# A change to a kernel

A Trainium2 kernel in raw Bass. Each change is traced through the code before it is run; then its result is given, and at the end why.

## The inputs

The reference program's inputs, by name, type and shape:

~~~text
L0_attn_x: float32 [4, 512, 256]
L0_attn_Wq: float32 [256, 256]
L0_attn_Wk: float32 [256, 16]
L0_attn_Wv: float32 [256, 16]
L0_attn_Wo: float32 [256, 256]
L0_ffn_gate_w: float32 [8, 256]
L0_ffn_gate_bias: float32 [8]
L0_ffn_shared_gw: float32 [704, 256]
L0_ffn_shared_dw: float32 [256, 352]
L0_ffn_up_w: float32 [8, 352, 256]
L0_ffn_down_w: float32 [8, 256, 176]
L1_attn_in_proj_w: float32 [1280, 256]
L1_attn_dt_in_proj_w: float32 [128, 256]
L1_attn_dt_proj_w: float32 [512, 128]
L1_attn_dt_proj_b: float32 [512]
L1_attn_conv_w: float32 [512, 4]
L1_attn_conv_b: float32 [512]
L1_attn_A_log: float32 [512, 16]
L1_attn_D: float32 [512]
L1_attn_out_proj_w: float32 [256, 512]
L1_ffn_gate_w: float32 [64, 256]
L1_ffn_gu_w: float32 [64, 128, 256]
L1_ffn_dp_w: float32 [64, 256, 64]
L1_ffn_sh_gate_w: float32 [64, 256]
L1_ffn_sh_up_w: float32 [64, 256]
L1_ffn_sh_down_w: float32 [256, 64]
L1_ffn_sh_gate1_w: float32 [1, 256]
~~~

## The kernel

This version passes the check below. Parts that the changes do not touch are left out, as marked.

~~~python
from contextlib import ExitStack
import concourse.bass as bass
from concourse import mybir
P = 128
ALU = mybir.AluOpType
ACT = mybir.ActivationFunctionType
AX = mybir.AxisListType
F32 = mybir.dt.float32
F32R = mybir.dt.float32r
BF16 = mybir.dt.bfloat16
U32 = mybir.dt.uint32
NEG = -1.0e30
TAKEN = -3.0e38
RING = 2
WSLOTS = 4
DECAYS = 4
def split_rows(tile, rows, expert_rows, experts):
    lo, hi = tile * P, tile * P + P
    cut = next((e * expert_rows for e in range(1, experts + 1) if lo < e * expert_rows < hi), lo + 64)
    return [(0, cut - lo, min(lo // expert_rows, experts)), (cut - lo, P, min(cut // expert_rows, experts))]
def macaron_kernel(nc, a, out):
    NBATCH, SEQ, C = a["L0_attn_x"].shape
    KT = C // P
    NT = SEQ // P
# ... lines 25 to 27 left out
    HD = a["L0_attn_Wk"].shape[1]
    SCALE = float(HD) ** -0.5
    HPT = P // HD
    E0, G0ROWS, _ = a["L0_ffn_up_w"].shape
    H0 = G0ROWS // 2
    HS = a["L0_ffn_shared_dw"].shape[1]
    TOP0 = 2
    ROWS0 = E0 * H0 + HS
    TILES0 = -(-ROWS0 // P)
    E1, G1ROWS, _ = a["L1_ffn_gu_w"].shape
    H1 = G1ROWS // 2
    PAIRS = E1 // 2
    TILES1 = PAIRS + 1
    R0, R1 = E0 + 1, E1 + 1
    DI, NST = a["L1_attn_A_log"].shape
# ... lines 43 to 46 left out
    OZ, OX, OB, OC = 0, DI, 2 * DI, 2 * DI + DXB
    WIN = OC + DI
    TAPS = a["L1_attn_conv_w"].shape[1]
    REC = 2 * KT * P + C
    assert (SEQ, C, KT, NT, HD, NST, JT, REP, H1, TOP0) == (512, 256, 2, 4, 16, 16, 4, 4, 64, 2)
    with ExitStack() as ctx:
        def sb(name, shape, dt=F32):
            return ctx.enter_context(nc.sbuf_tensor(name, shape, dt))
        def sem(name):
            return ctx.enter_context(nc.semaphore(name))
        wrec0 = nc.dram_tensor("wrec0", (TILES0, P, 2 * REC), F32, kind="Internal").ap()
        wrec1 = nc.dram_tensor("wrec1", (TILES1, P, 2 * REC), F32, kind="Internal").ap()
# ... lines 59 to 64 left out
        wslot = sb("wslot", [P, WSLOTS, 2, REC], F32R)
        iwh = sb("iwh", [P, RING, SEQ], F32R)
        iwl = sb("iwl", [P, RING, SEQ], F32R)
# ... lines 68 to 81 left out
        ident = sb("ident", [P, P])
# ... lines 83 to 85 left out
        zerob = sb("zerob", [P, SEQ], BF16)
# ... lines 87 to 95 left out
        lg = sb("lg", [P, NT, R1])
        ex = sb("ex", [P, NT, R1])
        mk = sb("mk", [P, NT, R1])
        wr = sb("wr", [P, NT, R1])
# ... lines 100 to 112 left out
        wts = [sq[:, c, 1, :] for c in range(RING)]
# ... lines 114 to 137 left out
        osb, o = region(o, NT, C)
# ... lines 139 to 162 left out
        ps = ctx.enter_context(nc.psum_tensor("ps", [P, 8, SEQ], F32))
# ... lines 164 to 193 left out
        logits_ready = sem("logits_ready")
        route_dve = sem("route_dve")
        route_exp = sem("route_exp")
        route_ready = sem("route_ready")
        route_turned = sem("route_turned")
        route_kept = sem("route_kept")
        route_stored = sem("route_stored")
        wrec_in = [sem(f"wrec_in{i}") for i in range(WSLOTS)]
        wbc_in = [sem(f"wbc_in{i}") for i in range(RING)]
        gate_ready = sem("gate_ready")
        up_ready = sem("up_ready")
        silu_done = sem("silu_done")
        prod_done = sem("prod_done")
        weighted = sem("weighted")
        hid_hi = sem("hid_hi")
        hid_lo = sem("hid_lo")
        down_done = sem("down_done")
        ffn_out = sem("ffn_out")
        x_updated = sem("x_updated")
        qkv_ready = sem("qkv_ready")
        q_kept = sem("q_kept")
        k_kept = sem("k_kept")
        v_kept = sem("v_kept")
        score_ready = sem("score_ready")
        max_found = sem("max_found")
        negmax = sem("negmax")
        prob_ready = sem("prob_ready")
        prob_turned = sem("prob_turned")
        probT_kept = sem("probT_kept")
        pv_done = sem("pv_done")
        inv_ready = sem("inv_ready")
        o_normed = sem("o_normed")
        o_turned = sem("o_turned")
        o_kept = sem("o_kept")
# ... lines 228 to 258 left out
        past_sp, past_pool, past_pe, past_dve = (sem(f"past_{e}") for e in ("sp", "pool", "pe", "dve"))
# ... lines 260 to 264 left out
        F0A, ATT, F0B, F1A, SSM, F1B = range(6)
        ROUTED = {F0A: 0, F0B: 1, F1A: 2, F1B: 3}
        TILES = {F0A: TILES0, F0B: TILES0, F1A: TILES1, F1B: TILES1}
        FFNS = [F0A, F0B, F1A, F1B]
        PAIRS_OF = NBATCH // 2
# ... lines 270 to 272 left out
        def tiles_before(layer, pr):
            return sum(PAIRS_OF * TILES[f] for f in FFNS if f < layer) + pr * TILES[layer]
        def slot_uses(layer, s):
            return len([t for t in range(TILES[layer]) if t % WSLOTS == s])
        def slot_count(layer, pr, s):
            return sum(PAIRS_OF * slot_uses(f, s) for f in FFNS if f < layer) + pr * slot_uses(layer, s)
        def ring_uses(layer, s):
            return len([t for t in range(TILES[layer]) if t % RING == s])
        def ring_count(layer, pr, s):
            return sum(PAIRS_OF * ring_uses(f, s) for f in FFNS if f < layer) + pr * ring_uses(layer, s)
        def dve_route_before(layer, chunk):
            n = 0
            for f in FFNS:
                if f < layer:
                    n = n + NBATCH * (D0 if f in (F0A, F0B) else D1)
            return n + chunk * (D0 if layer in (F0A, F0B) else D1)
        def ROUTED_EXP(layer, chunk):
            return ROUTED[layer] * NBATCH + chunk
        def x_before(layer):
            return KT * NBATCH * (layer + (JT - 1 if layer > SSM else 0))
# ... lines 293 to 297 left out
        NPREP = TILES0 + 1
        EPB = PAIRS // NBATCH
        def weight_pieces(g):
            if g == TILES0:
                return [(0, H1, a["L1_ffn_sh_gate_w"], a["L1_ffn_sh_up_w"], a["L1_ffn_sh_down_w"])]
            found, r, end = [], g * P, min(g * P + P, ROWS0)
            up, down = a["L0_ffn_up_w"], a["L0_ffn_down_w"]
            shared, sdown = a["L0_ffn_shared_gw"], a["L0_ffn_shared_dw"]
            while r < end:
                e = min(r // H0, E0)
                i = r - e * H0
                m = min((H0 if e < E0 else HS) - i, end - r)
                if e < E0:
                    w = up[e, i:i + m, :], up[e, H0 + i:H0 + i + m, :], down[e, :, i:i + m]
# ... lines 312 to 316 left out
        def padding(g):
            return {TILES0 - 1: ROWS0 - P * (TILES0 - 1), NPREP - 1: H1}.get(g, P)
# ... lines 319 to 321 left out
        def _(sp):
# ... lines 323 to 329 left out
            sp.dma_start(st_g0[0:E0, :], a["L0_ffn_gate_w"]).then_inc(w_loaded, 16)
            sp.dma_start(st_g1[0:E1, :], a["L1_ffn_gate_w"]).then_inc(w_loaded, 16)
            sp.dma_start(st_g1[E1:R1, :], a["L1_ffn_sh_gate1_w"]).then_inc(w_loaded, 16)
            def store_record(g):
                sp.wait_ge(rec_lo, g + 1 + RING)
                dst = wrec0[g] if g < TILES0 else wrec1[PAIRS]
                sp.dma_start(dst, wslot[:, g % WSLOTS, :, :].rearrange("p h w -> p (h w)").bitcast(F32)
                             ).then_inc(rec_stored[g % WSLOTS], 16)
            for g in range(NPREP):
# ... lines 339 to 341 left out
                for first, end, gate, up, down in weight_pieces(g):
                    dst = stage[:, s, 2, :].rearrange("p (k r) -> p k r", k=KT)[:, :, first:end]
                    sp.dma_start(stage[first:end, s, 0, :], gate).then_inc(stage_loaded[s], 16)
                    sp.dma_start(stage[first:end, s, 1, :], up).then_inc(stage_loaded[s], 16)
                    sp.dma_start(dst, down.rearrange("(k p) r -> p k r", p=P)).then_inc(stage_loaded[s], 16)
                if g >= WSLOTS:
                    store_record(g - WSLOTS)
            for g in range(NPREP - WSLOTS, NPREP):
                store_record(g)
            for s in range(WSLOTS):
                sp.wait_ge(rec_stored[s], 16 * len(range(s, NPREP, WSLOTS)))
            sp.sem_inc(route_stored, 16)
            for s in range(WSLOTS):
                sp.sem_inc(e_stored[s], 16)
            def route_out(layer, c, chunk, routed):
                sp.wait_ge(route_kept, routed + 1)
                sp.sem_inc(past_sp, 1)
                rows = R0 if layer in (F0A, F0B) else R1
                sp.dma_start(route_t.rearrange("r (b s) -> r b s", s=SEQ)[0:rows, chunk, :],
# ... lines 361 to 394 stand in the diff
                    for u in range(WSLOTS):
                        E = WSLOTS * h + u
                        sp.wait_ge(e_turned, E + 1)
                        sp.sem_inc(past_sp, 1)
                        for q in range(2):
                            e = bass.ds(2 * E + q, 1)
                            rows = slice(q * H1, q * H1 + H1)
                            sp.dma_start(estage[rows, u, 0, :], gu[e, 0:H1, :].rearrange("e i c -> (e i) c")).then_inc(e_loaded[u], 16)
                            sp.dma_start(estage[rows, u, 1, :], gu[e, H1:2 * H1, :].rearrange("e i c -> (e i) c")).then_inc(e_loaded[u], 16)
                            sp.dma_start(estage[:, u, 2, :].rearrange("p (k r) -> p k r", k=KT)[:, :, rows],
                                         dp[e, :, :].rearrange("e (k p) r -> p (e k) r", p=P)).then_inc(e_loaded[u], 16)
                    for u in range(WSLOTS):
                        E = WSLOTS * h + u
                        sp.wait_ge(e_lo, E + 2)
                        sp.sem_inc(past_sp, 1)
                        sp.dma_start(wrec1[bass.ds(E, 1), :, :].rearrange("t p w -> (t p) w"),
                                     wslot[:, u, :, :].rearrange("p h w -> p (h w)").bitcast(F32)).then_inc(e_stored[u], 16)
                for u in range(WSLOTS):
                    sp.wait_ge(e_stored[u], 16 * (PAIRS // WSLOTS) + 16)
            def ssm():
                def move_b(b, j):
                    rows = slice(2 * NST * j, 2 * NST * (j + 1))
                    sp.dma_start(bqh[:, j, :].bitcast(F32), bh_all[rows, b, :].bitcast(F32)).then_inc(bq_in[j], 16)
                    sp.dma_start(bql[:, j, :].bitcast(F32), bl_all[rows, b, :].bitcast(F32)).then_inc(bq_in[j], 16)
# ... lines 419 to 422 left out
                with sp.Fori(0, NBATCH - 1) as b:
                    for j in range(JT):
                        sp.wait_ge(bx_done, STEPS * b + NST * (j + 1) + RING)
                        sp.sem_inc(past_sp, 1)
                        move_b(b + 1, j)
            ffn(F0A)
            expert_records()
            ffn(F0B)
# ... lines 431 to 438 left out
        def turned_groups():
            groups = []
            for b in range(NBATCH):
                half = (xnat if b < 2 else xnat2).rearrange("p (t c) -> p t c", c=C)
                for k in range(KT):
                    srcs = [(half[:, (NT * b + i) % 8, k * P:k * P + P], i * P) for i in range(NT)]
# ... lines 445 to 467 left out
            for st, gw, n in ((st_g0, gw0, E0), (st_g1, gw1, R1)):
# ... lines 469 to 481 left out
        def _(pool):
            done = [0]
            def link(ins):
                done[0] += 1
                ins.then_inc(consts, 1)
                pool.wait_ge(consts, done[0])
# ... lines 488 to 519 left out
            for g in (TILES0 - 1, NPREP - 1):
# ... lines 521 to 525 left out
                pool.wait_ge(padded, 1 if g < TILES0 else 3)
                pool.memset(stage[:, s, 2, :].rearrange("p (k r) -> p k r", k=KT)[:, :, r:P], 0.0).then_inc(padded, 1)
            pool.sem_inc(weighted, RING)
            pool.sem_inc(y_added, RING)
            pool.sem_inc(y_gated, 1)
            def weigh(q, c, r):
                pool.wait_ge(prod_done, q + 1 + RING)
                pool.wait_ge(hid_lo, q + 1)
                pool.tensor_tensor(iw[:, c, :], prod[:, c, :], wbc[:, r, c, :], ALU.mult).then_inc(weighted, 1)
            def tile(layer, pr, t, r, nth, base):
                pool.wait_ge(wbc_in[r], 32 * (ring_count(layer, pr, r) + nth + 1))
                for c in range(2):
                    weigh(2 * (base + t) + c, c, r)
            def ffn(layer):
                n = TILES[layer]
                with pool.Fori(0, PAIRS_OF) as pr:
                    base = tiles_before(layer, pr)
                    with pool.Fori(0, n // RING) as i:
                        for u in range(RING):
                            tile(layer, pr, RING * i + u, u, i, base)
                    for t in range(n // RING * RING, n):
                        tile(layer, pr, t, t % RING, t // RING, base)
            def ssm():
# ... lines 549 to 560 left out
                with pool.Fori(0, NBATCH) as b:
# ... lines 562 to 574 left out
            ffn(F0A)
            ffn(F0B)
# ... lines 577 to 580 left out
        def _(pe):
            pe.wait_ge(consts, NCONST)
            for n, (srcs, rows, _) in enumerate(TURNED):
# ... lines 584 to 589 left out
                for src, at in srcs:
                    last = pe.transpose(ps[:, 4 + n % RING, at:at + rows], src, ident[0:rows, 0:rows])
                last.then_inc(m_turned, 1)
            for g in range(NPREP):
                s, bank = g % WSLOTS, 2 * (g % RING)
                pe.wait_ge(stage_loaded[s], stage_count(g))
                if padding(g) < P:
                    pe.wait_ge(padded, 2 if g < TILES0 else 4)
                pe.wait_ge(rec_lo, g + 1)
                for w in range(2):
                    for k in range(KT):
                        pe.transpose(ps[:, bank, (2 * k + w) * P:(2 * k + w + 1) * P], stage[:, s, w, k * P:k * P + P], ident[:])
                for k in range(KT):
                    last = pe.transpose(ps[:, bank + 1, k * P:k * P + P], stage[:, s, 2, k * P:k * P + P], ident[:])
                last.then_inc(rec_turned, 1)
            pe.sem_inc(down_done, RING)
            pe.sem_inc(e_turned, WSLOTS)
            pe.sem_inc(c_spread, RING)
            pe.sem_inc(route_turned, 1)
            pe.sem_inc(prob_turned, RING)
            pe.sem_inc(pv_done, RING)
            def product(bank, pairs, start=True, stop=True):
                for n, (w, v) in enumerate(pairs):
                    last = pe.matmul(bank, w, v, start=start and n == 0, stop=stop and n == len(pairs) - 1)
                return last
            def normalise(layer, b, c, x_count):
                R = layer * NBATCH + b
                pe.wait_ge(x_updated, x_count + 1)
                product(ps[:, 4 + c, :], [(ones[:], xT[:, k, b, :]) for k in range(KT)]).then_inc(mean_ready, 1)
                return R
            def variance(R, c):
                pe.wait_ge(squared, R + 1)
                product(ps[:, 6 + c, :], [(ones[:], sq[:, c, k, :]) for k in range(KT)]).then_inc(var_ready, 1)
            def route(layer, R, c, routed):
                gw, E = (gw0, E0) if layer in (F0A, F0B) else (gw1, R1)
                pe.wait_ge(xn_ready, KT * (R + 1))
                for i in range(NT):
                    last = product(ps[:, 4 + c, i * E:i * E + E],
                                   [(xn[:, c, k, i * P:i * P + P], gw[:, k, :]) for k in range(KT)])
                last.then_inc(logits_ready, 1)
            def route_turn(layer, c, routed):
# ... lines 631 to 637 stand in the diff
                for w, bank, free, ready in ((0, 4 + c, silu_done, gate_ready), (1, 6 + c, prod_done, up_ready)):
                    if w:
                        pe.wait_ge(prod_done, q + 1)
                    pairs = []
                    for k in range(KT):
                        at = slice((2 * k + w) * P, (2 * k + w + 1) * P)
# ... lines 644 to 656 stand in the diff
                with pe.Fori(0, PAIRS_OF) as pr:
                    base = tiles_before(layer, pr)
                    Rs = [normalise(layer, 2 * pr + c, c, x_before(layer)) for c in range(2)]
                    for c in range(2):
# ... lines 661 to 674 stand in the diff
                    def both(t, s, sprev, nth):
                        pe.wait_ge(wrec_in[s], 16 * (slot_count(layer, pr, s) + nth + 1))
# ... lines 677 to 695 stand in the diff
                    variance(R, 0)
                    pe.wait_ge(xn_ready, KT * (R + 1))
                    pe.wait_ge(e_lo, EPB * b + 1)
                    for m in range(KT):
                        product(ps[:, m, :], [(wq[:, k, m * P:m * P + P], xn[:, 0, k, :]) for k in range(KT)]).then_inc(qkv_ready, 1)
                    product(ps[:, 2, :], [(wk[:, k, :, :].rearrange("p m d -> p (m d)"), xn[:, 0, k, :]) for k in range(KT)]).then_inc(qkv_ready, 1)
                    for i in range(NT):
                        last = product(ps[:, 3, i * HD:i * HD + HD],
                                       [(xn[:, 0, k, i * P:i * P + P], wv[:, k, :]) for k in range(KT)])
                    last.then_inc(qkv_ready, 1)
                    pe.wait_ge(q_kept, KT * (b + 1))
                    pe.wait_ge(k_kept, HPT * (b + 1))
                    pe.wait_ge(v_kept, b + 1)
                    def scores(u):
                        U = NU * b + u
                        pe.wait_ge(prob_ready, U + 1)
                        for i, h, at, n in UNITS[u]:
                            pe.matmul(ps[:, 4 + u % RING, at * P:(at + n) * P], qT[:, h // HPT, i * P:i * P + P],
                                      kpad[:, h % HPT, 0:n * P], start=True, stop=False)
                            last = pe.matmul(ps[:, 4 + u % RING, (at + n - 1) * P:(at + n) * P], identb[:], maskb[:],
                                             start=False, stop=True)
                        last.then_inc(score_ready, 1)
                    def turn(u):
# ... lines 719 to 721 left out
                        for m in range(NT):
                            last = pe.transpose(ps[:, 6 + u % RING, m * P:m * P + P], prob[:, u % RING, m * P:m * P + P], ident[:])
                        last.then_inc(prob_turned, 1)
                    def values(u):
                        U = NU * b + u
                        pe.wait_ge(probT_kept, U + 1 + RING)
                        for i, h, at, n in UNITS[u]:
                            col = (i % 2) * C + h * HD
                            last = product(ps[:, 2 + i // 2, col:col + HD],
                                           [(probT[:, u % RING, (at + m) * P:(at + m + 1) * P], vt[:, m, :]) for m in range(n)])
                        last.then_inc(pv_done, 1)
                    def turn_experts(i):
# ... lines 734 to 736 left out
                        for w in range(2):
                            for k in range(KT):
                                pe.transpose(ps[:, 0, (2 * k + w) * P:(2 * k + w + 1) * P], estage[:, s, w, k * P:k * P + P], ident[:])
                        for k in range(KT):
                            last = pe.transpose(ps[:, 1, k * P:k * P + P], estage[:, s, 2, k * P:k * P + P], ident[:])
                        last.then_inc(e_turned, 1)
# ... lines 743 to 752 left out
                    for m in range(KT):
                        for i in range(NT):
                            last = pe.transpose(ps[:, 4 + m, i * P:i * P + P], osb[:, i, m * P:m * P + P], ident[:])
                        last.then_inc(o_turned, 1)
                    pe.wait_ge(o_kept, KT * (b + 1))
                    for k in range(KT):
                        last = product(ps[:, 6 + k, :], [(wo[:, m, k * P:k * P + P], oT[:, m, :]) for m in range(KT)])
                    last.then_inc(attn_out, 1)
            def ssm():
                for b in range(0, NBATCH, 2):
                    if b:
                        pe.wait_ge(centred, KT * (SSM * NBATCH + b))
                    Rs = [normalise(SSM, b + c, c, x_before(SSM)) for c in range(2)]
# ... lines 766 to 769 left out
                for b in range(NBATCH):
# ... lines 771 to 774 left out
                    product(ps[:, (2 * b) % 4, :], [(w_in[:, k, OB:OB + P], xns[:, b, k, :]) for k in range(KT)]).then_inc(b_ready, 1)
                    product(ps[:, (2 * b + 1) % 4, :], [(w_dtin[:, k, :], xns[:, b, k, :]) for k in range(KT)]).then_inc(dt_in_ready, 1)
                def project(N, m, b, j):
# ... lines 778 to 781 left out
                    pe.sem_inc(past_pe, 1)
                    if m == 3:
                        pairs = [(w_dt[:, j * P:(j + 1) * P], dt_in[:, b, :])]
                    else:
                        at = {0: OX, 1: OC, 2: OZ}[m] + j * P
                        pairs = [(w_in[:, k, at:at + P], xns[:, b, k, :]) for k in range(KT)]
                    product(ps[:, 4 + m % 2, :], pairs).then_inc(proj_ready, 1)
                def put_out(J, j):
                    pe.wait_ge(y_gated, J + 2)
                    pe.wait_ge(x_updated, x_before(SSM) + KT * J + 1)
# ... lines 792 to 798 left out
                with pe.Fori(0, NBATCH) as b:
                    after = (b + 1) % NBATCH
                    for j in range(JT):
# ... lines 802 to 807 left out
                        for n in range(NST):
                            s = STEPS * b + NST * j + n
                            pe.wait_ge(bx_done, s + 1)
                            product(ps[:, n % RING, :], [(sel_b[:, n, :], bqh[:, j, :]), (sel_b[:, n, :], bql[:, j, :])]).then_inc(b_spread, 1)
                            pe.wait_ge(hc_done, s + 1)
                            product(ps[:, 2 + n % RING, :], [(sel_c[:, n, :], iwh[:, j % RING, :]), (sel_c[:, n, :], iwl[:, j % RING, :])]).then_inc(c_spread, 1)
                            for m, name in enumerate(("x", "C", "z", "dt")):
# ... lines 815 to 823 left out
            ffn(F0A)
            attention()
            ffn(F0B)
# ... lines 827 to 829 left out
            pe.wait_ge(x_updated, x_before(6) + 1)
            for g in range(8):
                if g >= RING:
                    pe.wait_ge(out_kept, g - RING + 1)
                for i in range(2):
                    t = 2 * g + i
                    for k in range(KT):
                        last = pe.transpose(ps[:, g % RING, i * C + k * P:i * C + k * P + P],
                                            xT[:, k, t // NT, (t % NT) * P:(t % NT + 1) * P], ident[:])
                last.then_inc(out_turned, 1)
        @block.scalar
        def _(act):
            with nc.allow_non_contiguous_dma(reason="columns of 512 parameters, once"):
                act.dma_start(bias0[:], a["L0_ffn_gate_bias"].rearrange("(o e) -> o e", o=1).broadcast_to([P, E0])).then_inc(small_loaded, 16)
# ... lines 844 to 854 left out
            for g in range(NPREP):
# ... lines 856 to 859 left out
                act.activation(wslot[:, s, 0, :], ps[:, bank:bank + 2, :].rearrange("p k s -> p (k s)")[:, 0:REC],
                               ACT.Copy).then_inc(rec_hi, 1)
            act.sem_inc(silu_done, RING)
            act.sem_inc(proj_taken, RING)
            act.sem_inc(prob_ready, RING)
            def spread(layer, b, cs, into=None):
                R = [layer * NBATCH + b + c for c in cs]
                for c in cs:
                    act.wait_ge(centred, KT * (R[c] + 1))
                    act.activation(sq[:, c, :, :], xn[:, c, :, :] if into is None else into[c], ACT.Square).then_inc(squared, 1)
# ... lines 870 to 880 left out
            def hidden_hi(q, c):
                act.wait_ge(weighted, q + 1 + RING)
                act.wait_ge(down_done, q + 1)
                act.activation(iwh[:, c, :], iw[:, c, :], ACT.Copy).then_inc(hid_hi, 1)
            def ffn(layer):
                n = TILES[layer]
                with act.Fori(0, PAIRS_OF) as pr:
                    base = tiles_before(layer, pr)
                    R = spread(layer, 2 * pr, (0, 1))
                    for c in range(2):
                        act.wait_ge(xn_ready, KT * (R[c] + 1))
                        act.activation(xnh[:, c, :, :], xn[:, c, :, :], ACT.Copy).then_inc(xn_hi, 1)
                    for c in range(2):
                        routed = ROUTED[layer] * NBATCH + 2 * pr + c
                        if layer in (F0A, F0B):
                            act.wait_ge(logits_ready, routed + 1)
                            act.wait_ge(route_ready, routed + 1)
                            act.activation(ex[:, :, 0:E0], ps[:, 4 + c, 0:NT * E0].rearrange("p (i e) -> p i e", i=NT),
                                           ACT.Exp, scale=-1.0).then_inc(route_exp, 1)
                        else:
                            act.wait_ge(route_dve, dve_route_before(layer, 2 * pr + c) + 11)
                            act.activation(ex[:, :, 0:E1], ex[:, :, 0:E1], ACT.Exp)
                            act.activation(ex[:, :, E1:R1], lg[:, :, E1:R1], ACT.Exp, scale=-1.0).then_inc(route_exp, 1)
                    for c in range(2):
                        routed = ROUTED[layer] * NBATCH + 2 * pr + c
# ... lines 906 to 912 stand in the diff
                            silu(2 * (base + t) + c, c)
                            hidden_hi(2 * (base + t) + c, c)
            def attention():
                with act.Fori(0, NBATCH) as b:
                    spread(ATT, b, (0,))
                    for m in range(KT):
                        act.wait_ge(qkv_ready, 4 * b + m + 1)
                        act.activation(qT[:, m, :], ps[:, m, :], ACT.Copy).then_inc(q_kept, 1)
                    act.wait_ge(qkv_ready, 4 * (b + 1))
                    act.activation(vt[:, :, :], ps[:, 3, 0:NT * HD].rearrange("p (i d) -> p i d", i=NT), ACT.Copy).then_inc(v_kept, 1)
                    act.wait_ge(inv_ready, b + 1)
                    for u in range(NU):
                        U, r = NU * b + u, u % RING
                        act.wait_ge(negmax, U + 1)
                        act.wait_ge(prob_turned, U + 1)
                        for p, (i, h, at, n) in enumerate(UNITS[u]):
                            last = act.activation(prob[:, r, at * P:(at + n) * P], ps[:, 4 + r, at * P:(at + n) * P], ACT.Exp,
                                                  bias=nb[:, r, p:p + 1], scale=SCALE, accum_out=psums[:, i, h:h + 1])
                        last.then_inc(prob_ready, 1)
                        if u % PER_PAIR == 2:
# ... lines 933 to 935 left out
                            act.activation(wslot[:, i % WSLOTS, 0, :], ps[:, 0:2, :].rearrange("p k s -> p (k s)")[:, 0:REC],
                                           ACT.Copy).then_inc(e_hi, 1)
                    for m in range(KT):
                        act.wait_ge(o_turned, KT * b + m + 1)
                        act.activation(oT[:, m, :], ps[:, 4 + m, :], ACT.Copy).then_inc(o_kept, 1)
            def ssm():
# ... lines 942 to 945 left out
                for b in range(NBATCH):
                    act.wait_ge(b_ready, b + 1)
                    act.activation(bh_all[:, b, :], ps[:, (2 * b) % 4, :], ACT.Copy).then_inc(b_hi, 1)
                    act.wait_ge(dt_in_ready, b + 1)
                    act.activation(dt_in[:, b, :], ps[:, (2 * b + 1) % 4, :], ACT.Copy).then_inc(dt_in_kept, 1)
                def take(N, m, r, j, ring):
                    act.wait_ge(proj_ready, JOBS * N + m + 1)
                    if m == 0:
                        if ring:
                            act.wait_ge(bx_done, NST * (N - 1) + RING)
                        act.activation(xpad[:, r, TAPS - 1:XPAD], ps[:, 4, :], ACT.Copy).then_inc(proj_taken, 1)
                    elif m == 1:
                        if ring:
                            act.wait_ge(c_spread, NST * (N - 1) + RING)
                        act.activation(iwh[:, r, :], ps[:, 5, :], ACT.Copy).then_inc(proj_taken, 1)
# ... lines 961 to 985 left out
                with act.Fori(0, NBATCH) as b:
# ... lines 987 to 1006 left out
            ffn(F0A)
            attention()
            ffn(F0B)
# ... lines 1010 to 1013 left out
        def _(dve):
            dve.sem_inc(rec_lo, RING)
            dve.sem_inc(e_lo, 1)
            dve.sem_inc(x_updated, 1)
            dve.sem_inc(prod_done, RING)
            dve.sem_inc(hid_lo, RING)
            dve.sem_inc(probT_kept, RING)
            dve.sem_inc(inv_ready, 1)
            dve.sem_inc(route_ready, 1)
            dve.sem_inc(bx_done, RING)
            dve.sem_inc(hc_done, RING)
            dve.sem_inc(scanned, DECAYS)
# ... lines 1026 to 1030 left out
            for n, (_, rows, copies) in enumerate(TURNED):
                dve.wait_ge(m_turned, n + 1)
                for dst, view in copies:
                    last = dve.tensor_copy(dst, view(ps[:, 4 + n % RING, :]))
                last.then_inc(m_kept, 1)
            for g in range(NPREP):
                s, bank = g % WSLOTS, 2 * (g % RING)
                dve.wait_ge(rec_hi, g + 1)
                dve.tensor_tensor(wslot[:, s, 1, :], ps[:, bank:bank + 2, :].rearrange("p k s -> p (k s)")[:, 0:REC],
                                  wslot[:, s, 0, :], ALU.subtract).then_inc(rec_lo, 1)
            def normalise(layer, b, cs, into=None):
                R = [layer * NBATCH + b + c for c in cs]
                for c in cs:
                    dve.wait_ge(mean_ready, R[c] + 1)
                    for k in range(KT):
                        v = xn[:, c, k, :] if into is None else into[c][:, k, :]
                        dve.tensor_tensor(v, xT[:, k, b + c, :], ps[:, 4 + c, :], ALU.subtract).then_inc(centred, 1)
                for c in cs:
                    dve.wait_ge(rstd_ready, R[c] + 1)
                    for k in range(KT):
                        v = xn[:, c, k, :] if into is None else into[c][:, k, :]
                        dve.tensor_tensor(v, v, sq[:, c, 0, :], ALU.mult).then_inc(xn_ready, 1)
            def route(layer, chunk, c):
                routed = ROUTED[layer] * NBATCH + chunk
                start = dve_route_before(layer, chunk)
                done = [0]
                def link(ins):
                    done[0] += 1
                    ins.then_inc(route_dve, 1)
                    return ins
# ... lines 1061 to 1063 left out
                if layer in (F0A, F0B):
                    E = E0
                    dve.wait_ge(route_exp, ROUTED_EXP(layer, chunk) + 1)
                    link(dve.tensor_scalar(ex[:, :, 0:E], ex[:, :, 0:E], 1.0, None, ALU.add))
                    after()
                    link(dve.reciprocal(lg[:, :, 0:E], ex[:, :, 0:E]))
                    after()
                    link(dve.tensor_tensor(mk[:, :, 0:E], lg[:, :, 0:E], bias0[:, :].unsqueeze(1).broadcast_to([P, NT, E]), ALU.add))
                    after()
                    dve.sem_inc(past_dve, 1)
                    for i in range(NT):
                        link(dve.max(m8[:, i, :], mk[:, i, 0:E]))
                    after()
                    dve.sem_inc(past_dve, 1)
                    for i in range(NT):
                        link(dve.max_index(ix[:, i, :], m8[:, i, :], mk[:, i, 0:E]))
                    after()
                    link(dve.tensor_copy(ixf[:, :, :], ix[:, :, 0:TOP0]))
                    after()
                    io = iota0[:, :].unsqueeze(1).broadcast_to([P, NT, E])
                    link(dve.tensor_tensor(ex[:, :, 0:E], io, ixf[:, :, 0:1].broadcast_to([P, NT, E]), ALU.is_equal))
                    link(dve.tensor_tensor(mk[:, :, 0:E], io, ixf[:, :, 1:2].broadcast_to([P, NT, E]), ALU.is_equal))
                    after()
                    link(dve.tensor_tensor(ex[:, :, 0:E], ex[:, :, 0:E], mk[:, :, 0:E], ALU.add))
                    after()
                    link(dve.tensor_tensor(ex[:, :, 0:E], ex[:, :, 0:E], lg[:, :, 0:E], ALU.mult))
                    after()
                else:
                    E = E1
                    link(dve.tensor_copy(lg[:, :, :], ps[:, 4 + c, 0:NT * R1].rearrange("p (i e) -> p i e", i=NT)))
                    after()
                    dve.sem_inc(past_dve, 1)
                    for i in range(NT):
                        link(dve.max(m8[:, i, :], lg[:, i, 0:E]))
                    after()
                    dve.sem_inc(past_dve, 1)
                    for i in range(NT):
                        link(dve.match_replace(mk[:, i, 0:E], m8[:, i, :], lg[:, i, 0:E], TAKEN))
                    after()
                    link(dve.tensor_tensor(mk[:, :, 0:E], mk[:, :, 0:E], lg[:, :, 0:E], ALU.not_equal))
                    link(dve.tensor_tensor(ex[:, :, 0:E], lg[:, :, 0:E], m8[:, :, 0:1].broadcast_to([P, NT, E]), ALU.subtract))
                    after()
                    dve.wait_ge(route_exp, ROUTED_EXP(layer, chunk) + 1)
                    link(dve.tensor_tensor(ex[:, :, 0:E], ex[:, :, 0:E], mk[:, :, 0:E], ALU.mult))
                    link(dve.tensor_scalar(ex[:, :, E:R1], ex[:, :, E:R1], 1.0, None, ALU.add))
                    after()
                link(dve.tensor_reduce(rsum[:, :], ex[:, :, 0:E], AX.X, ALU.add))
                after()
                link(dve.reciprocal(rsum[:, :], rsum[:, :]))
                after()
                dve.wait_ge(route_turned, routed + 1)
                if layer in (F0A, F0B):
                    dve.memset(wr[:, :, E:E + 1], 1.0)
                else:
                    dve.reciprocal(wr[:, :, E:E + 1], ex[:, :, E:R1])
                dve.tensor_tensor(wr[:, :, 0:E], ex[:, :, 0:E], rsum[:, :].unsqueeze(2).broadcast_to([P, NT, E]),
                                  ALU.mult).then_inc(route_ready, 1)
                assert done[0] == (D0 if layer in (F0A, F0B) else D1), done
            def multiply(q, c):
                dve.wait_ge(up_ready, q + 1)
                dve.wait_ge(silu_done, q + 1 + RING)
                dve.wait_ge(weighted, q + 1)
                dve.tensor_tensor(prod[:, c, :], gact[:, c, :], ps[:, 6 + c, :], ALU.mult).then_inc(prod_done, 1)
            def hidden_lo(q, c):
                dve.wait_ge(hid_hi, q + 1)
                dve.wait_ge(down_done, q + 1)
                dve.tensor_tensor(iwl[:, c, :], iw[:, c, :], iwh[:, c, :], ALU.subtract).then_inc(hid_lo, 1)
            def ffn(layer):
                n = TILES[layer]
                with dve.Fori(0, PAIRS_OF) as pr:
                    base = tiles_before(layer, pr)
                    normalise(layer, 2 * pr, (0, 1))
                    for c in range(2):
                        dve.wait_ge(xn_hi, ROUTED[layer] * NBATCH + 2 * pr + c + 1)
                        dve.tensor_tensor(xnl[:, c, :, :], xn[:, c, :, :], xnh[:, c, :, :], ALU.subtract).then_inc(xn_lo, 1)
                    for c in range(2):
                        route(layer, 2 * pr + c, c)
                    with dve.Fori(0, n) as t:
                        for c in range(2):
                            multiply(2 * (base + t) + c, c)
                            hidden_lo(2 * (base + t) + c, c)
                    dve.wait_ge(ffn_out, PAIRS_OF * ROUTED[layer] + pr + 1)
                    for c in range(2):
                        for k in range(KT):
                            x = xT[:, k, 2 * pr + c, :]
                            dve.scalar_tensor_tensor(x, ps[:, 2 * c + k, :], 0.5, x, ALU.mult, ALU.add).then_inc(x_updated, 1)
            def attention():
                with dve.Fori(0, NBATCH) as b:
                    normalise(ATT, b, (0,))
                    dve.wait_ge(qkv_ready, 4 * b + 3)
                    for m in range(HPT):
                        dve.tensor_scalar(kpad[:, m, :], ps[:, 2, :], headmask[:, m:m + 1], None, ALU.mult).then_inc(k_kept, 1)
                    for u in range(NU + 1):
                        U, r = NU * b + u, u % RING
                        if u < NU:
                            dve.wait_ge(score_ready, U + 1)
                            S = ps[:, 4 + r, :]
                            if len(UNITS[u]) == 1:
                                last = dve.tensor_reduce(mx[:, r, 0:1], S, AX.X, ALU.max)
                                np_ = 1
                            elif UNITS[u][1][3] == 2:
                                last = dve.tensor_reduce(mx[:, r, :], S.rearrange("p (h k) -> p h k", h=2), AX.X, ALU.max)
                                np_ = 2
                            else:
                                dve.tensor_reduce(mx[:, r, 0:1], S[:, 0:3 * P], AX.X, ALU.max)
                                last = dve.tensor_reduce(mx[:, r, 1:2], S[:, 3 * P:SEQ], AX.X, ALU.max)
                                np_ = 2
                            last.then_inc(max_found, 1)
# ... lines 1172 to 1179 left out
                        if u < NU and u % PER_PAIR == 3:
                            i = u // PER_PAIR
                            dve.wait_ge(e_hi, EPB * b + i + 1)
                            dve.tensor_tensor(wslot[:, i % WSLOTS, 1, :], ps[:, 0:2, :].rearrange("p k s -> p (k s)")[:, 0:REC],
                                              wslot[:, i % WSLOTS, 0, :], ALU.subtract).then_inc(e_lo, 1)
# ... lines 1185 to 1194 left out
                    for k in range(KT):
                        x = xT[:, k, b, :]
                        dve.tensor_tensor(x, ps[:, 6 + k, :], x, ALU.add).then_inc(x_updated, 1)
            def ssm():
# ... lines 1199 to 1204 left out
                def split_c(N, r):
                    dve.wait_ge(proj_taken, JOBS * N + 2 + RING)
                    dve.tensor_tensor(iwl[:, r, :], ps[:, 5, :], iwh[:, r, :], ALU.subtract).then_inc(c_lo, 1)
                def conv(N, r, j, k):
# ... lines 1209 to 1212 left out
                    else:
                        dve.wait_ge(conv_tap, (TAPS - 1) * N + k)
                        ins = dve.scalar_tensor_tensor(xact[:, r, :], tap, w, xact[:, r, :], ALU.mult, ALU.add)
# ... lines 1216 to 1224 left out
                def add_out(J, b):
                    for k in range(KT):
                        x = xT[:, k, b, :]
                        dve.wait_ge(y_out, KT * J + k + 1)
                        dve.wait_ge(x_updated, x_before(SSM) + KT * J + 1)
                        dve.tensor_tensor(x, ps[:, 6 + k, :], x, ALU.add).then_inc(x_updated, 1)
# ... lines 1231 to 1292 left out
~~~

## The check

Each version is built for the chip and then run in the instruction-level simulator with its race detector on. The run must end, and the outputs must be finite and agree with the reference within bounds. A version can fail by a data race, a semaphore race, a deadlock, NaN or inf, wrong values, a read of memory that it has not written, or a refusal by the build. The simulator fills memory that was never written with NaN and refuses most reads of bytes that still belong to an earlier tile.

## Change 1, to the kernel above

~~~diff
--- before.py
+++ after.py
@@ -361,34 +361,45 @@
                              wts[c][0:rows, :]).then_inc(route_stored, 16)
                 sp.wait_ge(route_stored, 16 * routed + 32)
                 sp.sem_inc(past_sp, 1)
-            def load_tile(layer, pr, t, s, r, g, pieces, first):
+            def load_record(layer, t, s, g):
                 src = wrec0 if layer in (F0A, F0B) else wrec1
-                if first is None or first >= WSLOTS:
-                    sp.wait_ge(down_done, 2 * (g - WSLOTS + 1) + RING)
-                    sp.sem_inc(past_sp, 1)
+                sp.wait_ge(down_done, 2 * (g - WSLOTS + 1) + RING)
+                sp.sem_inc(past_sp, 1)
                 sp.dma_start(wslot[:, s, :, :].rearrange("p h w -> p (h w)").bitcast(F32), src[bass.ds(t, 1), :, :].rearrange("t p w -> (t p) w")).then_inc(wrec_in[s], 16)
-                if first is None or first >= RING:
-                    sp.wait_ge(weighted, 2 * (g - RING + 1) + RING)
-                    sp.sem_inc(past_sp, 1)
+            def load_routing(pr, r, g, pieces):
+                sp.wait_ge(weighted, 2 * (g - RING + 1) + RING)
+                sp.sem_inc(past_sp, 1)
                 for lo, hi, row in pieces:
                     src = route_t.rearrange("r (q s) -> r q s", s=SEQ)[bass.ds(row, 1), bass.ds(2 * pr, 2), :]
                     sp.dma_start(wbc[lo:hi, r, :, :], src.broadcast_to([hi - lo, 2, SEQ])).then_inc(wbc_in[r], 16)
             def ffn(layer):
+                n = TILES[layer]
                 with sp.Fori(0, PAIRS_OF) as pr:
                     base = tiles_before(layer, pr)
+                    sp.wait_ge(down_done, 2 * base + RING)
+                    sp.sem_inc(past_sp, 1)
+                    for t in range(WSLOTS):
+                        src = wrec0 if layer in (F0A, F0B) else wrec1
+                        sp.dma_start(wslot[:, t, :, :].rearrange("p h w -> p (h w)").bitcast(F32), src[t]).then_inc(wrec_in[t], 16)
                     for c in range(2):
                         route_out(layer, c, 2 * pr + c, ROUTED[layer] * NBATCH + 2 * pr + c)
-                    sp.wait_ge(down_done, 2 * base + RING)
-                    sp.sem_inc(past_sp, 1)
                     if layer in (F0A, F0B):
-                        for t in range(TILES0):
-                            load_tile(layer, pr, t, t % WSLOTS, t % RING, base + t, split_rows(t, ROWS0, H0, E0), t)
+                        for t in range(n):
+                            load_routing(pr, t % RING, base + t, split_rows(t, ROWS0, H0, E0))
+                            if t + WSLOTS < n:
+                                load_record(layer, t + WSLOTS, t % WSLOTS, base + t + WSLOTS)
                     else:
-                        with sp.Fori(0, PAIRS // WSLOTS) as i:
+                        turns = PAIRS // WSLOTS - 1
+                        with sp.Fori(0, turns) as i:
                             for u in range(WSLOTS):
                                 t = WSLOTS * i + u
-                                load_tile(layer, pr, t, u, u % RING, base + t, [(0, H1, 2 * t), (H1, P, 2 * t + 1)], None)
-                        load_tile(layer, pr, PAIRS, 0, 0, base + PAIRS, [(0, H1, E1), (H1, P, E1)], None)
+                                load_routing(pr, u % RING, base + t, [(0, H1, 2 * t), (H1, P, 2 * t + 1)])
+                                load_record(layer, t + WSLOTS, u, base + t + WSLOTS)
+                        for t in range(WSLOTS * turns, n):
+                            rows = (2 * t, 2 * t + 1) if t < PAIRS else (E1, E1)
+                            load_routing(pr, t % RING, base + t, [(0, H1, rows[0]), (H1, P, rows[1])])
+                            if t + WSLOTS < n:
+                                load_record(layer, t + WSLOTS, t % WSLOTS, base + t + WSLOTS)
             def expert_records():
                 gu, dp = a["L1_ffn_gu_w"], a["L1_ffn_dp_w"]
                 with sp.Fori(0, PAIRS // WSLOTS) as h:
@@ -631,7 +642,7 @@
                 rows = R0 if layer in (F0A, F0B) else R1
                 pe.wait_ge(route_ready, routed + 2)
                 for i in range(NT):
-                    last = pe.transpose(ps[0:rows, 6 + c, i * P:i * P + P], wr[:, i, 0:rows], ident[:])
+                    last = pe.transpose(ps[0:rows, c, i * P:i * P + P], wr[:, i, 0:rows], ident[:])
                 last.then_inc(route_turned, 1)
             def gate_up(q, c, s):
                 pe.wait_ge(silu_done, q + 1)
@@ -644,13 +655,14 @@
                         pairs += [(wslot[:, s, 0, at], xnh[:, c, k, :]), (wslot[:, s, 0, at], xnl[:, c, k, :]),
                                   (wslot[:, s, 1, at], xnh[:, c, k, :])]
                     product(ps[:, bank, :], pairs).then_inc(ready, 1)
-            def down(q, c, s):
+            def down(q, c, s, start=False, stop=False):
                 pe.wait_ge(hid_lo, q + 1 + RING)
                 for k in range(KT):
                     at = slice(2 * KT * P + k * P, 2 * KT * P + k * P + P)
-                    for w, v in ((wslot[:, s, 0, at], iwh[:, c, :]), (wslot[:, s, 0, at], iwl[:, c, :]),
-                                 (wslot[:, s, 1, at], iwh[:, c, :])):
-                        last = pe.matmul(ps[:, 2 * c + k, :], w, v, start=False, stop=False, skip_group_check=True)
+                    for n, (w, v) in enumerate(((wslot[:, s, 0, at], iwh[:, c, :]), (wslot[:, s, 0, at], iwl[:, c, :]),
+                                                (wslot[:, s, 1, at], iwh[:, c, :]))):
+                        last = pe.matmul(ps[:, 2 * c + k, :], w, v, start=start and n == 0, stop=stop and n == 2,
+                                         skip_group_check=True)
                 last.then_inc(down_done, 1)
             def ffn(layer):
                 n = TILES[layer]
@@ -661,14 +673,8 @@
                         variance(Rs[c], c)
                     for c in range(2):
                         route(layer, Rs[c], c, None)
-                    for c in range(2):
-                        route_turn(layer, c, ROUTED[layer] * NBATCH + 2 * pr + c)
-                    pe.wait_ge(x_updated, x_before(layer) + 2 * KT * pr + 1)
-                    for k in range(2 * KT):
-                        pe.matmul(ps[:, k, :], zerob[:, 0:P], zerob[:], start=True, stop=False, skip_group_check=True)
                     pe.wait_ge(xn_lo, ROUTED[layer] * NBATCH + 2 * pr + 2)
-                    pe.wait_ge(route_kept, ROUTED[layer] * NBATCH + 2 * pr + 2)
-                    def first(t, s, nth):
+                    def gates(t, s, nth):
                         pe.wait_ge(wrec_in[s], 16 * (slot_count(layer, pr, s) + nth + 1))
                         for c in range(2):
                             gate_up(2 * (base + t) + c, c, s)
@@ -677,19 +683,24 @@
                         for c in range(2):
                             down(2 * (base + t) - 2 + c, c, sprev)
                             gate_up(2 * (base + t) + c, c, s)
-                    first(0, 0, 0)
-                    turns = (n - 1) // WSLOTS
+                    gates(0, 0, 0)
+                    pe.wait_ge(x_updated, x_before(layer) + 2 * KT * pr + 1)
+                    for c in range(2):
+                        route_turn(layer, c, ROUTED[layer] * NBATCH + 2 * pr + c)
+                    gates(1, 1, 0)
+                    pe.wait_ge(route_kept, ROUTED[layer] * NBATCH + 2 * pr + 2)
+                    for c in range(2):
+                        down(2 * base + c, c, 0, start=True)
+                    turns = (n - 2) // WSLOTS
                     with pe.Fori(0, turns) as i:
                         for u in range(WSLOTS):
-                            s = (u + 1) % WSLOTS
-                            both(WSLOTS * i + u + 1, s, u, i + (u + 1) // WSLOTS)
-                    for t in range(turns * WSLOTS + 1, n):
+                            s = (u + 2) % WSLOTS
+                            both(WSLOTS * i + u + 2, s, (u + 1) % WSLOTS, i + (u + 2) // WSLOTS)
+                    for t in range(turns * WSLOTS + 2, n):
                         both(t, t % WSLOTS, (t - 1) % WSLOTS, t // WSLOTS)
                     for c in range(2):
-                        down(2 * (base + n) - 2 + c, c, (n - 1) % WSLOTS)
-                    for k in range(2 * KT):
-                        last = pe.matmul(ps[:, k, :], zerob[:, 0:P], zerob[:], start=False, stop=True, skip_group_check=True)
-                    last.then_inc(ffn_out, 1)
+                        down(2 * (base + n) - 2 + c, c, (n - 1) % WSLOTS, stop=True)
+                    pe.sem_inc(ffn_out, 1)
             def attention():
                 with pe.Fori(0, NBATCH) as b:
                     R = normalise(ATT, b, 0, x_before(ATT) + KT * b)
@@ -906,7 +917,7 @@
                         rows = R0 if layer in (F0A, F0B) else R1
                         act.wait_ge(route_turned, routed + 2)
                         act.wait_ge(route_stored, 16 * routed + 16)
-                        act.activation(wts[c][0:rows, :], ps[0:rows, 6 + c, :], ACT.Copy).then_inc(route_kept, 1)
+                        act.activation(wts[c][0:rows, :], ps[0:rows, c, :], ACT.Copy).then_inc(route_kept, 1)
                     act.activation(tiny[:, 0:1], epsc[:, 0:1], ACT.Silu)
                     with act.Fori(0, n) as t:
                         for c in range(2):
~~~

### Trace

1. Hunks in order.
 - SP `load_tile` is split into `load_record` (`wslot`, `wrec_in`, `down_done`) and `load_routing` (`wbc`, `wbc_in`, `weighted`). Four records are fetched before `route_out`.
 - PE `route_turn` moves from banks `6 + c` to banks `c`.
 - `down` gains `start`/`stop` for banks 0 to 3.
 - PE `ffn` loses the zero matmuls that opened and closed banks 0 to 3. `gates(0)` now comes before `route_turn`, `gates(1)` after it, then `down` of tile 0. `both` starts at tile 2. `ffn_out` is raised by `pe.sem_inc`.
 - ACT reads the turned weights from banks `c`.

2. SP, tile counts. `load_record(layer, t + WSLOTS, t % WSLOTS, base + t + WSLOTS)` waits `down_done >= 2 * (g - 3) + 2`. With base 0 and t = 0, g = 4, so the wait is 4: the initial 2 plus both downs of tile 0. Slot 0 was last read by tile 0, so the number fits. A middle trip, t = 3, g = 7, waits for 10, that is, tiles 0 to 3. The four preloads wait `2 * base + RING`, which is all downs of earlier pairs. Before the first layer SP waits for every `rec_stored`, so prep records have left the slots.

3. SP, routing. `load_routing` with g = base waits `weighted >= 2 * (base - 1) + 2`, already met by earlier tiles. With g = base + 2 it waits `2 * base + 4`, both weighings of tile 0, whose ring half is reused. In the F1 layers the loop covers `PAIRS // WSLOTS - 1` turns and the tail covers the rest up to `n`. Its last record is t + 4 = PAIRS, in slot 0, and it is fetched once. `wrec_in` counts therefore match `slot_count`.

4. Can the new order deadlock? SP issues routing 1 only after `down` of tile 0. `down` of tile 0 needs `gates(1)`, which needs record 1 (preloaded) and `silu_done >= 3`, from silu of tile 0. ACT reaches that silu after `route_kept`, and `route_turn` precedes `gates(1)` on PE. `prod_done` for tile 0 comes from DVE after its routes. `down` of tile 0 needs routing 0, which SP issues right after `route_out`. Routing t + 1 waits on nothing later than `down` of tile t. No cycle appears.

5. Banks 0 and 1 for the turned weights. PE waits `x_updated >= x_before(layer) + 4 * pr + 1` first, so DVE has read the previous pair's result. PE then waits `route_kept >= ... + 2` before `down(2 * base + c, c, 0, start=True)`, so ACT's reads of both banks are complete. The new start matmul covers the whole 512-column bank on 128 partitions, so the bits are reset and the data overwritten. The later w, v terms and tiles accumulate. This place closes.

6. What did `gates(0)` overtake? The logits are written by `product(ps[:, 4 + c, i * E:i * E + E], ...)`, banks 4 and 5. In F0 they are read by ACT: `act.activation(ex[:, :, 0:E0], ps[:, 4 + c, 0:NT * E0]...)`. In F1 the reader is DVE: `link(dve.tensor_copy(lg[:, :, :], ps[:, 4 + c, 0:NT * R1]...))`. `gate_up` writes the gate product into bank `4 + c` with a start matmul. Does anything make PE wait for those readers?

7. Before the change `route_turn` came first, and its `pe.wait_ge(route_ready, routed + 2)` held PE until DVE had finished the route of that chunk, hence after the logits were read. The new order runs `gates(0, 0, 0)` before it. The waits left are these:
 - `xn_lo >= 2 * pr + 2` (first layer). DVE raises it before calling `route`, and it depends on ACT's `xn_hi`, which ACT issues before the Exp.
 - `wrec_in[0] >= 16`, a DMA preloaded early.
 - `silu_done >= q + 1`. For q = 0 and 1 this is 1 and 2, met by `act.sem_inc(silu_done, RING)`. In later pairs it is met by earlier tiles.
 - `prod_done >= q + 1`, met likewise by DVE's initial 2.
 None follows the Exp or the `lg` copy of this pair.

8. Is the overlap merely possible? For c = 1 in F0A, ACT's Exp waits `route_ready >= routed + 1` = 2, which DVE raises only at the end of chunk 0's chain of additions, maxima, reductions and reciprocals. PE needs none of that chain to reach `gate_up(1, 1, 0)`, so it can fill bank 5 with the gate product while the logits of chunk 1 still wait to be read. For c = 0 the Exp of bank 4 follows `xn_hi` on ACT with no edge to PE's write. The Trainium skill's PSUM page says that two engines on one bank and quadrant at once collide and that nothing arbitrates. Here the read and the write are unordered on the same columns, so the suspicion of step 6 stands.

9. Could the variance or x wait repair it? `pe.wait_ge(x_updated, ...)` stands after `gates(0, 0, 0)` and concerns the previous pair. The `up` half writes banks 6 and 7, which held the variance. PE passed `xn_ready` for both chunks in `route`, and DVE produced it after `rstd_ready`, so that half is safe. Only banks 4 and 5 are exposed.

10. The end of `ffn`. `last.then_inc(ffn_out, 1)` on a matmul became `pe.sem_inc(ffn_out, 1)`. DVE waits on `ffn_out` and reads `ps[:, 2 * c + k, :]`. The skill's PSUM page warns that an increment made by the sequencer can fire while the earlier matmul is still in flight, and asks for the increment on the producing instruction. DVE's own last `down_done` wait is `2 * (base + n)`, two short of the last tile's downs because of the initial 2. If `sem_inc` is such a sequencer increment, this is a second unordered access, on banks 0 to 3. How the builder lowers it is not shown, so the verdict does not need it.

11. Ranking. The logits conflict in banks 4 and 5 is met first, in the first pair of F0A, and no printed wait orders it on any schedule. The `ffn_out` fault comes at the pair's end. Overwritten logits would also give wrong routing, but the race detector is on and would meet the unordered PSUM access before outputs are compared. The forecast is a data race.

Verdict before the run: it fails with a data race (chance of passing: 4 in 100).

### Result

The version failed with a data race.

~~~text
PsumBankConflict: PSUM bank conflict (core 0): PE WRITE(ps) and the earlier Activation READ(ps) both use PSUM bank 4, partitions 0-31, and nothing orders them: the earlier instruction is Activation instruction #35 and engine PE is only synchronized with Activation instructions through #34.
Prior Instruction I-6638 : ACT Activation wait:S[route_ready]>=R[Activation_tmp_6612] out=[dt.float32@ex_set:[[260, 128], [65, 4], [1, 8]]] in=[dt.float32@ps_set+2048:[[4096, 128], [1, 32]], 0, -1, 0] func=ActivationFunctionType.Exp  update:S[route_exp]++1
Current Instruction I-2773 :  PE Matmult wait:S[silu_done]>=R[PE_tmp_2770] out=[dt.float32@ps_set+2048:[[4096, 128], [1, 512]]] in=[dt.float32r@xnh_set:[[2048, 128], [1, 512]], dt.float32r@wslot_set:[[6144, 128], [1, 128]]] start_tensor_calc=True stop_tensor_calc=False tile_size=(128, 128) tile_position=(0, 0) 
~~~

## Trying a fix

Steps 6 to 8 found this fault: Activation #35, I-6638, is the Exp reading the logits in bank 4, and I-2773 is the gate matmul writing there on `silu_done`, synchronised only through #34. PE needs `route_exp` per chunk. Step 10's `ffn_out` is mended too.

~~~diff
--- before.py
+++ after.py
@@ -678,4 +678,6 @@
                         pe.wait_ge(wrec_in[s], 16 * (slot_count(layer, pr, s) + nth + 1))
                         for c in range(2):
+                            if t == 0:
+                                pe.wait_ge(route_exp, ROUTED_EXP(layer, 2 * pr + c) + 1)
                             gate_up(2 * (base + t) + c, c, s)
                     def both(t, s, sprev, nth):
@@ -701,4 +703,5 @@
                     for c in range(2):
                         down(2 * (base + n) - 2 + c, c, (n - 1) % WSLOTS, stop=True)
+                    pe.wait_ge(down_done, 2 * (base + n) + RING)
                     pe.sem_inc(ffn_out, 1)
             def attention():
~~~

`route_exp` follows the Exp in F0; in F1 it follows `route_dve` at 11, past the `lg` copy. Chunk 1's Exp needs `route_ready` from chunk 0 but no new `route_turn`, so no cycle appears. `down_done` reaches `2 * (base + n) + RING` with the last down, so `ffn_out` follows the matmuls. The remaining risk is the early record fetch before F1B, should left-out SSM lines share `wslot`. A pass is likely. Chance of passing: 76 in 100.

The patched version passed the check.

The pass confirms that no conflict on banks 4 and 5 is left; the patched version was not run on a chip. It cures the fault. Chunk 1's gate product now waits for chunk 0's route, so that overlap is given up, and in F1 `route_exp` comes later than the `lg` copy needs. The `down_done` wait before `ffn_out` was not tested alone. The forecast's `wslot` risk rests on left-out lines.

## Why change 1 failed

The rule: a write to a PSUM bank must be ordered against every access that another engine makes to that bank in the same 32-partition quadrant; here it has to come after the last read of the logits. It comes from the race detector's bank check. Before the change, `route_turn` came first, and its `pe.wait_ge(route_ready, routed + 2)` held PE until the logits had been read.

A chip could be harmed, if the two accesses overlap: the PSUM page says the hardware neither arbitrates nor stalls, raises `PSUM_COLLISION`, and colliding reads mostly get wrong data. The order is also missing for the data, since the gate product overwrites the logits. Not run.

The trace in hindsight. Steps 6 to 8 decided it, and they hold. The recounted values hold as well: 10 for g = 7, 2 for chunk 1's Exp, and `2 * (base + n)` as DVE's last `down_done` wait, two short of the last tile's downs.

Step 9 rests partly on left-out lines, those reading the variance banks. The bank 5 case of step 8 was not shown by a run of its own. Step 10 left the lowering of `pe.sem_inc(ffn_out, 1)` open, and step 11's "fault" there stays unproven: the first run stopped earlier, and the patched version puts a wait for all the downs before that increment.

To carry over. When matmuls are hoisted above a step that waits, list the PSUM accesses of other engines which that wait ordered, and for each bank and quadrant that the hoisted matmuls write find another order, by a wait or a chain of waits, that covers the earlier accesses there.
